# A change to a kernel

A Trainium2 kernel in Tile for eight cores. Each change is traced through the code before it is run; then its result is given, and at the end why.

## The inputs

From the reference program:

~~~python
kernel_name = 'mk_conv_attn_hybrid_d2_conv_nchw512_r2_e1adaa'
~~~

The reference program's inputs, by name, type and shape, before any split over the cores:

~~~text
x: bfloat16 [4, 256, 32, 32]
L0_conv_wk: bfloat16 [128, 256]
L0_conv_bk: bfloat16 [128]
L0_conv_wv: bfloat16 [128, 256]
L0_conv_bv: bfloat16 [128]
L0_conv_wq: bfloat16 [128, 256]
L0_conv_bq: bfloat16 [128]
L0_conv_wwg: bfloat16 [128, 128]
L0_conv_bn1_g: bfloat16 [128]
L0_conv_bn1_b: bfloat16 [128]
L0_conv_bn1_m: bfloat16 [128]
L0_conv_bn1_v: bfloat16 [128]
L0_conv_wout: bfloat16 [256, 128]
L0_conv_bout: bfloat16 [256]
L0_conv_bn2_g: bfloat16 [256]
L0_conv_bn2_b: bfloat16 [256]
L0_conv_bn2_m: bfloat16 [256]
L0_conv_bn2_v: bfloat16 [256]
L1_attn_w_qkv: bfloat16 [256, 768]
L1_attn_w_out: bfloat16 [256, 256]
L1_attn_b_out: bfloat16 [256]
L1_ffn_Wr: bfloat16 [256, 8]
L1_ffn_W1: bfloat16 [8, 256, 1024]
L1_ffn_b1: bfloat16 [8, 1024]
L1_ffn_W2: bfloat16 [8, 1024, 256]
L1_ffn_b2: bfloat16 [8, 256]
~~~

## The kernel

This version passes the check below. Parts that the changes do not touch are left out, as marked.

~~~python
import numpy as np
import ml_dtypes
import concourse.bass as bass
from concourse import mybir
from concourse.kernels.custom_comms.operand import get_peer_info
from concourse.libnrt import PhysicalAddress, logical_to_physical_core_id
BF = mybir.dt.bfloat16
F32 = mybir.dt.float32
F32R = mybir.dt.float32r
I32 = mybir.dt.int32
I16 = mybir.dt.int16
U32 = mybir.dt.uint32
AF = mybir.ActivationFunctionType
ALU = mybir.AluOpType
AX = mybir.AxisListType
ET = mybir.EngineType
def input_shard_spec():
    return {"x": (("core_a", "core_b"), None, None, None)}
def kernel(tc, ins, outs):
    nc = tc.nc
    out = outs[0]
    mm = nc.tensor.matmul
    V_, A_, G_ = nc.vector, nc.scalar, nc.gpsimd
# ... lines 24 to 37 left out
    ):
        names = iter(range(10 ** 6))
        def bank(b, shape=(128, 512), dtype=F32):
            return psum.tile(list(shape), dtype, name=f"b{b}_{next(names)}", offset=2048 * b)
        xf = ins["x"][0].rearrange("(g p) h w -> p g (h w)", p=128)
        xb = cp.tile([128, 2, 1024], BF, name="xb")
        cstt = cp.tile([128, 532], BF, name="cstt")
        wkvq = cp.tile([128, 3, 256], BF, name="wkvq")
        pra = cp.tile([2, 128], BF, name="pra")
        bkr = cp.tile([1, 128], BF, name="bkr")
        prb = cp.tile([16, 128], BF, name="prb")
        prc = cp.tile([80, 128], BF, name="prc")
        wout = cp.tile([128, 2, 128], BF, name="wout")
        wwg = cp.tile([128, 128], BF, name="wwg")
        wqkv = cp.tile([128, 2, 768], BF, name="wqkv")
        awo = cp.tile([128, 2, 256], BF, name="awo")
        wr = cp.tile([128, 2, 8], BF, name="wr")
        def row(k, n=1):
            return ins[k][:].rearrange("(g p) -> g p", g=n)
# ... lines 57 to 80 left out
        ident = cstt[:, 0:128]
        tri = cstt[:, 128:256]
        cen = cstt[:, 256:384]
        neg = cstt[:, 384:512]
        inv256 = cstt[:, 512:513]
        iota8 = cstt[:, 520:528]
        heads = cstt[:, 528:532]
        iota2 = cp.tile([128, 1024], I16, name="iota2")
        G_.iota(iota2[:], [[2, 1024]], base=0, channel_multiplier=0, allow_small_or_imprecise_dtypes=True)
        hb_pool = G_.partition_id() % 2
        onesb = cp.tile([128, 128], BF, name="onesb")
        V_.memset(onesb[:], 1.0)
        xg = [cp.tile([128, 1536], BF, name=f"xg{k}") for k in range(2)]
# ... lines 94 to 96 left out
        eps5 = cp.tile([128, 1], F32, name="eps5")
        V_.memset(eps5[:], 1e-5)
        ln16 = cp.tile([128, 1], F32, name="ln16")
        V_.memset(ln16[:], -float(np.log(16.0)))
        yes = [cp.tile([128, 2, 512], BF, name=f"ye{i}") for i in range(2)]
        for y_ in yes:
            V_.memset(y_[:], 0.0)
        W1 = wp.tile([128, 8, 2, 1024], BF, name="W1")
        W2 = wp.tile([128, 8, 8, 256], BF, name="W2")
        every = [[wp.tile([128, 8, 256], BF, name=f"every{c}{h}") for h in range(2)] for c in range(2)]
        tb = cp.tile([128, 2, 1024], BF, name="tb")
        tbo = cp.tile([128, 2, 512], BF, name="tbo")
        wc = cp.tile([128, 2, 768], BF, name="wc")
        wrc = cp.tile([128, 2, 2, 8], BF, name="wrc")
        prf = cp.tile([128, 96], F32, name="prf")
        bvq = cp.tile([128, 2], F32, name="bvq")
        QT = cp.tile([128, 2, 512], BF, name="QT")
        KT = cp.tile([128, 2, 1024], BF, name="KT")
        KTs = cp.tile([128, 256], BF, name="KTs")
        Vt = cp.tile([128, 8, 256], BF, name="Vt")
        OT = cp.tile([128, 2, 512], BF, name="OT")
        t2 = [cp.tile([128, 512], BF, name=f"t2{c}") for c in range(2)]
        sq2 = [cp.tile([128, 512], BF, name=f"sq2{c}") for c in range(2)]
# ... lines 120 to 124 left out
        ):
# ... lines 126 to 128 left out
            identr = sp.tile([128, 128], F32R, name="identr")
            G_.tensor_copy(identr[:], ident)
            wT = sp.tile([128, 3, 256], BF, name="wT")
            def wtrans(i, b):
                pt = bank(b, (128, 256), BF)
                for g in range(2):
                    nc.tensor.transpose(pt[:, g * 128:(g + 1) * 128], wkvq[:, i, g * 128:(g + 1) * 128], ident)
                V_.tensor_copy(wT[:, i], pt[:])
            vr = sp.tile([128, 1024], F32R, name="vr")
            qr = sp.tile([128, 1024], F32R, name="qr")
            def proj(i, s, b):
                pq = bank(b)
                for g in range(2):
                    mm(pq[:], lhsT=wT[:, i, g * 128:(g + 1) * 128], rhs=xb[:, g, s * 512:(s + 1) * 512], start=(g == 0), stop=(g == 1))
                return pq
# ... lines 144 to 157 left out
            kT = sp.tile([128, 8, 128], F32, name="kT")
# ... lines 159 to 161 left out
            def smm(nb):
                S = Ss[nb] = bank(Sb[nb % 3], (128, 1024))
                for s in range(2):
                    sl = slice(s * 512, s * 512 + 512)
                    mm(S[:, sl], lhsT=vr[:, nb * 128:(nb + 1) * 128], rhs=qr[:, sl], start=True, stop=True)
            def sexp(nb):
                nm = ep.tile([128, 1], F32, name="nm")
                V_.tensor_reduce(nm[:], Ss[nb][:], axis=AX.X, op=ALU.max, negate=True)
                E = ap_.tile([128, 1024], BF, tag="P", name="E")
                Z = ep.tile([128, 1], F32, name="Z")
                A_.activation(E[:], Ss[nb][:], AF.Exp, bias=nm[:], accum_out=Z[:])
                Es[nb] = (E, Z)
            def norm1(nb, eng=G_):
                rz = ep.tile([128, 1], F32, name="rz")
                V_.reciprocal(rz[:], Es[nb][1][:])
                ks = ep.tile([128, 128], BF, name="ks")
                eng.tensor_scalar(ks[:], kT[:, nb], rz[:], None, op0=ALU.mult)
                rzs[nb] = ks
            pks = {}
            def kproj(hf):
                pk = pks[hf] = bank(6 + hf, (128, 4, 128))
                mm(pk[:], lhsT=onesb[0:1, :], rhs=bkr[:].unsqueeze(1).to_broadcast([1, 4, 128]), start=True, stop=False)
                for j in range(4):
                    nb = hf * 4 + j
                    for g in range(2):
                        mm(pk[:, j], lhsT=xb[:, g, nb * 128:(nb + 1) * 128], rhs=wT[:, 0, g * 128:(g + 1) * 128], start=False, stop=(j == 3 and g == 1))
            def kcopy(hf):
                A_.copy(kT[:, hf * 4:hf * 4 + 4].rearrange("p a b -> p (a b)"), pks[hf][:].rearrange("p a b -> p (a b)"))
            def av1(nb):
                for s in range(2):
                    mm(pav[s][:], lhsT=rzs[nb][:], rhs=Es[nb][0][:, s * 512:(s + 1) * 512], start=(nb == 0), stop=(nb == 7))
            sv = cp.tile([128, 3], F32, name="sv")
            s1 = cp.tile([128, 1], F32, name="s1")
            s2 = cp.tile([128, 2], F32, name="s2")
            u = cp.tile([128, 1], F32, name="u")
            ub = cp.tile([128, 1], BF, name="ub")
            wos = sp.tile([128, 2, 128], BF, name="wos")
            wosT = sp.tile([128, 256], BF, name="wosT")
            woT = sp.tile([128, 256], BF, name="woT")
            wcmb = sp.tile([128, 256], BF, name="wcmb")
            bet0 = sp.tile([128, 2], F32, name="bet0")
            beta = sp.tile([128, 2], F32, name="beta")
            def prep1a():
                pp = bank(6, (128, 16), BF)
                nc.tensor.transpose(pp[:], prb[:], ident[0:16, 0:16])
                V_.tensor_copy(prf[:, 0:16], pp[:])
                G_.tensor_copy(sv[:, 0:1], prf[:, 3:4])
                G_.tensor_copy(sv[:, 1:3], prf[:, 12:14])
            def wload():
                G_.tensor_copy(W1[:, :, 0, 0:1], prf[:, 0:8].unsqueeze(2))
                G_.tensor_copy(W2[:, :, 0, 0:1], prf[:, 0:8].unsqueeze(2))
                for e in range(8):
                    nc.sync.dma_start(out=W1[:, e], in_=ins["L1_ffn_W1"][e].rearrange("(k p) h -> p k h", p=128))
                    nc.sync.dma_start(out=W2[:, e], in_=ins["L1_ffn_W2"][e].rearrange("(m p) c -> p m c", p=128))
            def prep1b():
                A_.activation(sv[:], sv[:], AF.Ln, bias=eps5[:])
                A_.activation(sv[:], sv[:], AF.Exp, scale=-0.5)
            def prep1c():
                V_.tensor_mul(s2[:], sv[:, 1:3], prf[:, 6:8])
                V_.tensor_mul(s1[:], sv[:, 0:1], prf[:, 0:1])
            def prep1d(g):
                G_.tensor_scalar(wos[:, g], wout[:, g], s2[:, g:g + 1], None, op0=ALU.mult)
            def prep1e():
                G_.tensor_mul(u[:], prf[:, 2:3], s1[:])
                G_.tensor_sub(ub[:], prf[:, 1:2], u[:])
                G_.tensor_sub(bet0[:], prf[:, 4:6], prf[:, 10:12])
                G_.tensor_mul(bet0[:], bet0[:], s2[:])
                G_.tensor_add(bet0[:], bet0[:], prf[:, 8:10])
            def centre(g, b, o, w, pt=None, q=0):
                pt = pt or bank(b)
                for k in range(2):
                    mm(pt[:, q:q + w], lhsT=(cen if k == g else neg), rhs=wqkv[:, k, o:o + w], start=(k == 0), stop=(k == 1))
                return pt
# ... lines 235 to 278 left out
            def residual(s):
                for g in range(2):
                    po[s, g] = bank(2 * s + g)
                    mm(po[s, g][:], lhsT=ident, rhs=xb[:, g, s * 512:(s + 1) * 512], start=True, stop=False)
# ... lines 283 to 301 left out
            av = [sp.tile([128, 512], BF, name=f"av{s}") for s in range(2)]
            A_.copy(av[0][:], pav[0][:])
            V_.tensor_copy(av[1][:], pav[1][:])
            sq = sp.tile([128, 2, 1024], BF, name="sq")
# ... lines 306 to 313 left out
            A_.activation(tb[:, 0, h1], po[1, 0][:], AF.Relu, bias=beta[:, 0:1])
            A_.activation(tb[:, 1, h1], po[1, 1][:], AF.Relu, bias=beta[:, 1:2])
            V_.tensor_mul(sq[:, :, h0], tb[:, :, h0], tb[:, :, h0])
            G_.tensor_copy(tbo[:], tb[:, :, bass.ds(hb_pool * 512, 512)])
            V_.tensor_mul(sq[:, :, h1], tb[:, :, h1], tb[:, :, h1])
            A_.copy(wc[:, 1, 0:512], c1[:])
            st = [bank(0, (128, 8)), bank(1, (128, 8))]
            rt = sp.tile([128, 8], F32, name="rt")
            rtr = sp.tile([128, 8], F32R, name="rtr")
            rtf = rtr[:].bitcast(F32)
            m2 = sp.tile([128, 8], F32, name="m2")
            def stats(i, src, s):
                for b in range(4 * s, 4 * s + 4):
                    for k in range(2):
                        mm(st[i][:, b:b + 1], lhsT=src[:, k, b * 128:(b + 1) * 128], rhs=inv256, start=(k == 0), stop=(k == 1))
            def kproj2(g, s, b):
                pk = bank(b)
                for k in range(2):
                    mm(pk[:], lhsT=wc[:, k, 256 + g * 128:256 + (g + 1) * 128], rhs=tb[:, k, s * 512:(s + 1) * 512], start=(k == 0), stop=(k == 1))
                return pk
            def qproj(g, b):
                pq = bank(b)
                for k in range(2):
                    mm(pq[:], lhsT=wc[:, k, g * 128:(g + 1) * 128], rhs=tbo[:, k], start=(k == 0), stop=(k == 1))
                return pq
            stats(0, tb, 0)
            stats(1, sq, 0)
            stats(0, tb, 1)
            stats(1, sq, 1)
            A_.activation(m2[:], st[0][:], AF.Square)
            V_.tensor_sub(rt[:], st[1][:], m2[:])
            V_.tensor_scalar(rt[:], rt[:], 0.0, None, op0=ALU.max)
            Ku = sp.tile([128, 1024], F32, name="Ku")
            Ku1 = sp.tile([128, 1024], F32, name="Ku1")
            Qu = sp.tile([128, 2, 512], F32, name="Qu")
            A_.activation(rt[:], rt[:], AF.Ln, bias=eps5[:])
            A_.activation(rtr[:], rt[:], AF.Exp, scale=-0.5)
            rt16 = cp.tile([128, 2], F32, name="rt16")
            A_.activation(rt16[:], rt[:, 0:2], AF.Exp, scale=-0.5, bias=ln16[:])
            pq0 = qproj(0, 4)
            V_.tensor_copy(Qu[:, 0], pq0[:])
            rto = sp.tile([128, 4], F32R, name="rto")
            V_.tensor_copy(rto[:], rtr[:, bass.ds(hb_dve * 4, 4)])
            pk0 = [kproj2(0, 0, 6), None]
            A_.copy(KT[:, 0, 0:256], pk0[0][:, 0:256])
            A_.copy(Ku[:, 256:512], pk0[0][:, 256:512])
            def qscale(b):
                qrep = bank(b)
                for b in range(4):
                    mm(qrep[:, b * 128:(b + 1) * 128], lhsT=rto[:, b:b + 1].to_broadcast([128, 128]), rhs=identr[:], start=True, stop=True)
                return qrep
            pk0[1] = kproj2(0, 1, 7)
            A_.copy(Ku[:, 512:1024], pk0[1][:])
            qrep = qscale(1)
            pk1 = [kproj2(1, 0, 0), None]
            A_.copy(Ku1[:, 0:512], pk1[0][:])
            V_.tensor_mul(QT[:, 0], Qu[:, 0], qrep[:])
            def krep(b):
                rep_ = bank(b, (128, 1024))
                for b in range(8):
                    mm(rep_[:, b * 128:(b + 1) * 128], lhsT=rtr[:, b:b + 1].to_broadcast([128, 128]), rhs=identr[:], start=True, stop=True)
                return rep_
            krs = []
            def k0scale():
                krs.append(krep(6))
                V_.tensor_mul(KT[:, 0, 256:1024], Ku[:, 256:1024], krs[0][:, 256:1024])
            def q1():
                pq = qproj(1, 1)
                V_.tensor_copy(Qu[:, 1], pq[:])
                V_.tensor_mul(QT[:, 1], Qu[:, 1], krs[0][:, bass.ds(hb_dve * 512, 512)])
            def prep5(b):
                pp = bank(b, (128, 80), BF)
                nc.tensor.transpose(pp[:], prc[:], ident[0:80, 0:80])
                V_.tensor_copy(prf[:, 16:96], pp[:])
            def prep6(b):
                pc = bank(b, (128, 16))
                for g in range(2):
                    for k in range(2):
                        mm(pc[:, g * 8:8 + g * 8], lhsT=(cen if k == g else neg), rhs=wr[:, k], start=(k == 0), stop=(k == 1))
                pcv = pc[:].rearrange("p (g e) -> p g e", g=2)
                V_.tensor_copy(wrc[:, :, 0], pcv)
                V_.tensor_tensor(wrc[:, :, 1], pcv, wrc[:, :, 0], op=ALU.subtract)
            def kg1(b):
                pk1[1] = kproj2(1, 1, b)
                V_.tensor_copy(Ku1[:, 512:1024], pk1[1][:])
            def k1scale():
                V_.tensor_mul(KT[:, 1], Ku1[:], krs[0][:])
                V_.tensor_mul(KTs[:], KT[:, 0, 0:256], krs[0][:, 0:256])
            def vstep(v, b):
                pv = bank(b, (128, 2, 256))
                for j in range(2):
                    for k in range(2):
                        mm(pv[:, j], lhsT=tb[:, k, (2 * v + j) * 128:(2 * v + j + 1) * 128], rhs=wc[:, k, 512:768], start=(k == 0), stop=(k == 1))
                V_.tensor_tensor(Vt[:, 2 * v:2 * v + 2], pv[:], rtf[:, 2 * v:2 * v + 2].unsqueeze(2).to_broadcast([128, 2, 256]), op=ALU.mult)
            for c in range(2):
                for h in range(2):
                    G_.memset(every[c][h][:, 1:8], 0.0)
            its = [(g, jb) for g in range(2) for jb in range(8)]
            Ps, acc = {}, {}
            slots = iter([4, 2] * 6 + [6, 4, 2] * 20)
            def scores(it):
                g, jb = it
                for pr in range(2):
                    S = bank(next(slots), (128, 2, 512))
                    for j in range(2):
                        h = pr * 2 + j
                        mm(S[:, j], lhsT=KT[32 * h:32 * h + 32, g, jb * 128:(jb + 1) * 128], rhs=QT[32 * h:32 * h + 32, g], start=True, stop=True)
                    P = ap_.tile([128, 2, 512], BF, tag="P", name="P")
                    A_.activation(P[:], S[:], AF.Exp, scale=(rt16[:, jb:jb + 1] if it in its[:2] else 1.0 / 16.0))
                    Ps[it, pr] = P
            def avs(it, prs=(0, 1)):
                g, jb = it
                if jb == 0 and 0 in prs:
                    acc[g] = [bank(0), bank(1)]
                a = acc[g]
                hh = [h for pr in prs for h in (2 * pr, 2 * pr + 1)]
                for h in hh:
                    mm(a[1][32 * h:32 * h + 32], lhsT=onesb[:, 0:32], rhs=Ps[it, h // 2][:, h % 2], start=(jb == 0), stop=(jb == 7), tile_position=(0, 32 * h))
                for h in hh:
                    mm(a[0][32 * h:32 * h + 32], lhsT=Vt[:, jb, g * 128 + 32 * h:g * 128 + 32 * h + 32], rhs=Ps[it, h // 2][:, h % 2], start=(jb == 0), stop=(jb == 7), tile_position=(0, 32 * h))
                if g == 1 and jb < 7:
                    for h in range(4):
                        mm(a[0][32 * h:32 * h + 32], lhsT=xg[0][:, 1024:1056], rhs=xg[0][:, 1024:1536], start=False, stop=False, tile_position=(0, 32 * h))
            rd = [ao_.tile([128, 512], F32, name=f"rd{g}") for g in range(2)]
            nu = ao_.tile([128, 512], F32, name="nu")
            dn = ao_.tile([128, 512], F32, name="dn")
            LIMIT = 60.0
            bnd = ao_.tile([128, 2, 2], F32, name="bnd")
            bprod = ao_.tile([128, 2], F32, name="bprod")
            bprb = ao_.tile([128, 2], BF, name="bprb")
            bmax = ao_.tile([1, 1], F32, name="bmax")
            flag = ao_.tile([1, 1], I32, name="flag")
            def bound_a():
                G_.tensor_copy(KT[:, 0, 0:256], KTs[:])
                for i, t, n in ((0, QT, 512), (1, KT, 1024)):
                    src, w = sq[:, :, 0:n], n
                    V_.tensor_scalar(src.bitcast(I16), t[:].bitcast(I16), 0x7FFF, None, op0=ALU.bitwise_and)
                    while w > 128:
                        w //= 2
                        V_.tensor_max(src[:, :, 0:w], src[:, :, 0:w], src[:, :, w:2 * w])
                    V_.tensor_reduce(bnd[:, i], src[:, :, 0:w], axis=AX.X, op=ALU.max)
                V_.tensor_mul(bprod[:], bnd[:, 0], bnd[:, 1])
                V_.tensor_copy(bprb[:], bprod[:])
            def bound_b():
                pb = bank(next(slots), (1, 8))
                for g in range(2):
                    mm(pb[:, 4 * g:4 * g + 4], lhsT=bprb[:, g:g + 1], rhs=heads, start=True, stop=True)
                V_.tensor_reduce(bmax[:], pb[:], axis=AX.X, op=ALU.max)
                V_.tensor_scalar(flag[:], bmax[:], 16.0 * LIMIT, None, op0=ALU.is_gt)
            def norm_g0():
                V_.tensor_copy(dn[:], acc[0][1][:])
                V_.tensor_copy(nu[:], acc[0][0][:])
                V_.reciprocal(rd[0][:], dn[:])
                V_.tensor_mul(OT[:, 0], nu[:], rd[0][:])
            def exact_attention():
                QTf = QT[:].rearrange("p g n -> p (g n)")
                KTf = KT[:].rearrange("p g n -> p (g n)")
                OTf = OT[:].rearrange("p g n -> p (g n)")
                with tc.For_i(0, 8, 1) as it:
                    g = it // 4
                    po_ = bank(by, (128, 128))
                    xq = ao_.tile([128, 128], BF, name="xq")
                    xk = ap_.tile([128, 1024], BF, tag="P", name="xk")
                    xv = ap_.tile([128, 8, 128], BF, tag="P", name="xv")
                    V_.tensor_copy(xq[:], QTf[:, bass.ds(it * 128, 128)])
                    V_.tensor_copy(xk[:], KTf[:, bass.ds(g * 1024, 1024)])
                    V_.tensor_copy(xv[:], Vt[:, :, bass.ds(g * 128, 128)])
                    for h in range(4):
                        hp = slice(32 * h, 32 * h + 32)
                        S = bank(bx, (128, 1024))
                        for s in range(2):
                            mm(S[:, s * 512:(s + 1) * 512], lhsT=xq[hp, :], rhs=xk[hp, s * 512:(s + 1) * 512], start=True, stop=True)
                        nm = ao_.tile([128, 1], F32, name="xnm")
                        V_.tensor_reduce(nm[:], S[:], axis=AX.X, op=ALU.max, negate=True)
                        V_.tensor_scalar(nm[:], nm[:], 1.0 / 16.0, None, op0=ALU.mult)
                        E = ap_.tile([128, 1024], BF, tag="P", name="xE")
                        Z = ao_.tile([128, 1], F32, name="xZ")
                        A_.activation(E[:], S[:], AF.Exp, scale=1.0 / 16.0, bias=nm[:], accum_out=Z[:])
                        V_.reciprocal(Z[:], Z[:])
                        V_.tensor_scalar(E[:], E[:], Z[:], None, op0=ALU.mult)
                        pt = bank(by + 1, (128, 8, 128), BF)
                        for j in range(8):
                            nc.tensor.transpose(pt[:, j], E[:, j * 128:(j + 1) * 128], ident)
                        EtT = ap_.tile([128, 8, 128], BF, tag="P", name="xT")
                        V_.tensor_copy(EtT[:], pt[:])
                        for j in range(8):
                            mm(po_[hp], lhsT=xv[:, j, 32 * h:32 * h + 32], rhs=EtT[:, j], start=(j == 0), stop=(j == 7), tile_position=(0, 32 * h))
                    V_.tensor_copy(OTf[:, bass.ds(it * 128, 128)], po_[:])
            scores(its[0])
            k0scale()
            vstep(0, 0)
# ... lines 505 to 515 left out
            def drain(n):
                while len(pend) > n:
                    p = pend.pop(0)
                    avs(p)
                    if p == (0, 7):
                        norm_g0()
            for i, it in enumerate(its[5:], 5):
                drain(max(4 - max(i - 5, 0), 2 if i < 13 else 1))
                scores(it)
                pend.append(it)
                if i == 6:
                    b = next(slots)
                    prep5(b)
                    prep6(b + 1)
                    bound_a()
                if i == 9:
                    bound_b()
            drain(2)
            _, (fl,) = nc.values_load_multi_w_load_instructions(
                flag[0:1, :], engines=[ET.PE, ET.Activation, ET.DVE, ET.Pool, ET.SP], min_val=0, max_val=1, skip_runtime_bounds_check_because="a comparison gives 0 or 1")
            b0 = next(slots)
            po2 = [bank(b0), bank(b0 + 1)]
            bx, by = [b for b in (2, 4, 6) if b != b0]
            def outproj_a():
                for c in range(2):
                    mm(po2[c][:], lhsT=ident, rhs=tbo[:, c], start=True, stop=False)
                    mm(po2[c][:], lhsT=awo[:, 0, c * 128:(c + 1) * 128], rhs=OT[:, 0], start=False, stop=False)
            def outproj_b(s):
                sl = slice(s * 256, s * 256 + 256)
                for c in range(2):
                    mm(po2[c][:, sl], lhsT=awo[:, 1, c * 128:(c + 1) * 128], rhs=OT[:, 1, sl], start=False, stop=(s == 1))
            with tc.If(fl) as cmp:
                avs(its[-2])
                avs(its[-1])
# ... lines 550 to 553 left out
            with cmp.Else():
# ... lines 555 to 559 left out
                for s in range(2):
                    sl = slice(s * 256, s * 256 + 256)
                    A_.activation(rd[1][:, sl], rd[1][:, sl], AF.Exp, scale=-1.0)
                    V_.tensor_mul(OT[:, 1, sl], acc[1][0][:, sl], rd[1][:, sl])
                    outproj_b(s)
            A_.activation(t2[0][:], po2[0][:], AF.Identity, bias=prf[:, 14:15])
            V_.tensor_scalar(t2[1][:], po2[1][:], prf[:, 15:16], None, op0=ALU.add)
            A_.activation(sq2[0][:], t2[0][:], AF.Square)
            V_.tensor_mul(sq2[1][:], t2[1][:], t2[1][:])
        with tc.sbuf_pool(name="qp", bufs=1) as qp, tc.sbuf_pool(name="l2p", bufs=1) as lp:
            z2t = [qp.tile([128, 256], BF, name=f"z2t{c}") for c in range(4)]
            Pd = [qp.tile([128, 1024], BF, name=f"Pd{c}") for c in range(4)]
            yT = qp.tile([128, 2, 1536], BF, name="yT")
            G = [qp.tile([128, 2, 512], BF, name=f"G{i}") for i in range(4)]
            regs = qp.tile([128, 16], I32, name="regs")
            regsd = qp.tile([128, 16], I32, name="regsd")
            if True:
                def warm(t, n, w=512):
                    for _ in range(n):
                        mm(t[:, 0:w], lhsT=onesb[:], rhs=xg[0][:, 1024:1024 + w], start=True, stop=True)
                dummy = bank(0)
                warm(dummy, 6, 128)
                pl = bank(5, (128, 4, 8))
                for c in range(4):
                    n = 0
                    for k in range(2):
                        for hl in range(2):
                            mm(pl[:, c], lhsT=t2[k][:, c * 128:(c + 1) * 128], rhs=wrc[:, k, hl], start=(n == 0), stop=(n == 3))
                            n += 1
                ptr = bank(4, (128, 4, 256), BF)
                for c in range(4):
                    for k in range(2):
                        nc.tensor.transpose(ptr[:, c, k * 128:(k + 1) * 128], t2[k][:, c * 128:(c + 1) * 128], ident)
                st2 = bank(6, (128, 2, 4))
                for i, src in ((0, t2), (1, sq2)):
                    for c in range(4):
                        for k in range(2):
                            mm(st2[:, i, c:c + 1], lhsT=src[k][:, c * 128:(c + 1) * 128], rhs=inv256, start=(k == 0), stop=(k == 1))
                mx = lp.tile([128, 4, 8], F32, name="mx")
                ix = lp.tile([128, 4, 8], U32, name="ix")
                for c in range(4):
                    V_.max(mx[:, c], pl[:, c])
                for c in range(4):
                    V_.max_index(ix[:, c], mx[:, c], pl[:, c])
                oh = lp.tile([128, 2, 4, 8], BF, name="oh")
                gt = lp.tile([128, 2, 4, 8], BF, name="gt")
                i8 = iota8.unsqueeze(1).to_broadcast([128, 4, 8])
                for i in range(2):
                    V_.tensor_tensor(oh[:, i], i8, ix[:, :, i:i + 1].to_broadcast([128, 4, 8]), op=ALU.is_equal)
                for i in range(2):
                    V_.tensor_tensor(gt[:, i], i8, ix[:, :, i:i + 1].to_broadcast([128, 4, 8]), op=ALU.is_gt)
                sd = lp.tile([128, 2, 4, 8], BF, name="sd")
                V_.tensor_add(sd[:, 0], oh[:, 0], oh[:, 1])
                V_.tensor_add(gt[:, 0], gt[:, 0], gt[:, 1])
                pr = bank(7, (128, 4, 8))
                sel, lts = sd[:, 0], gt[:, 0]
                warm(dummy, 4, 128)
                prf_ = pr[:].rearrange("p a b -> p (a b)")
                for c in range(4):
                    mm(pr[:], lhsT=onesb[:], rhs=lts[:, c:c + 1].to_broadcast([128, 4, 8]), start=(c == 0), stop=False)
                for c in range(4):
                    mm(pr[:, c], lhsT=tri, rhs=sel[:, c], start=False, stop=(c == 3))
                    if c < 3:
                        mm(pr[:, c + 1:4], lhsT=onesb[:], rhs=sel[:, c:c + 1].to_broadcast([128, 3 - c, 8]), start=False, stop=False)
                pc = bank(5, (128, 2, 8))
                for i, src in ((0, sel), (1, lts)):
                    for c in range(4):
                        mm(pc[:, i], lhsT=onesb[:], rhs=src[:, c], start=(c == 0), stop=(c == 3))
                warm(dummy, 5)
                V_.tensor_sub(sd[:, 1], oh[:, 0], oh[:, 1])
                rs = lp.tile([128, 4], F32, name="rs")
                ed = lp.tile([128, 4], F32, name="ed")
                A_.activation(rs[:], st2[:, 0], AF.Square)
                V_.tensor_sub(rs[:], st2[:, 1], rs[:])
                V_.tensor_sub(ed[:], mx[:, :, 1], mx[:, :, 0])
                V_.tensor_scalar(rs[:], rs[:], 0.0, None, op0=ALU.max)
                A_.activation(rs[:], rs[:], AF.Ln, bias=eps5[:])
                A_.activation(rs[:], rs[:], AF.Exp, scale=-0.5)
                pp = lp.tile([128, 2, 4, 8], F32, name="pp")
                psd = lp.tile([128, 2, 4], F32, name="psd")
                V_.tensor_tensor(pp[:], sd[:], pr[:].unsqueeze(1).to_broadcast([128, 2, 4, 8]), op=ALU.mult)
                nb_ = lp.tile([128, 4], F32, name="nb")
                V_.scalar_tensor_tensor(nb_[:], in0=st2[:, 0], scalar=-1.0, in1=rs[:], op0=ALU.mult, op1=ALU.mult)
                V_.tensor_reduce(psd[:], pp[:], axis=AX.X, op=ALU.add)
                for c in (0, 1):
                    A_.activation(z2t[c][:], ptr[:, c], AF.Identity, scale=rs[:, c:c + 1], bias=nb_[:, c:c + 1])
                Pa = lp.tile([128, 3, 1024], I16, name="Pa")
                Pb = lp.tile([128, 2, 1024], BF, name="Pb")
                for c in (1, 2, 3):
                    A_.activation(Pa[:, c - 1], iota2[:], AF.Abs, scale=-1.0, bias=psd[:, 0, c:c + 1])
                V_.tensor_mul(ed[:], ed[:], rs[:])
                p2 = lp.tile([128, 2, 4], F32, name="p2")
                V_.tensor_add(p2[:, 0], psd[:, 0], psd[:, 1])
                V_.tensor_sub(p2[:, 1], psd[:, 0], psd[:, 1])
                pab = lp.tile([128, 4], F32, name="pab")
                V_.scalar_tensor_tensor(pab[:], in0=psd[:, 1], scalar=-1.0, in1=psd[:, 1], op0=ALU.mult, op1=ALU.max)
                px = [bank(i) for i in range(4)]
                A_.activation(ed[:], ed[:], AF.Exp)
                gwarm = lp.tile([128, 4], F32, name="gwarm")
                A_.activation(gwarm[:], ed[:], AF.Gelu)
                for i in range(2):
                    V_.tensor_scalar(Pb[:, i], iota2[:], p2[:, i, 0:1], None, op0=ALU.is_equal)
                V_.tensor_add(Pd[0][:], Pb[:, 0], Pb[:, 1])
                V_.tensor_scalar(regs[:, 0:8], pc[:, 0], 1.0, None, op0=ALU.max)
                V_.tensor_copy(regs[:, 8:16], pc[:, 1])
                def disp(c):
                    for i in range(4):
                        mm(px[i][:], lhsT=z2t[c][:, (i % 2) * 128:(i % 2) * 128 + 128], rhs=Pd[c][:, (i // 2) * 512:(i // 2) * 512 + 512], start=(c == 0), stop=(c == 3))
                disp(0)
                V_.tensor_scalar(Pd[1][:], Pa[:, 0], pab[:, 1:2], None, op0=ALU.is_equal)
                for c in (2, 3):
                    V_.tensor_scalar(z2t[c][:], ptr[:, c], rs[:, c:c + 1], nb_[:, c:c + 1], op0=ALU.mult, op1=ALU.add)
                disp(1)
                for c in (2, 3):
                    V_.tensor_scalar(Pd[c][:], Pa[:, c - 1], pab[:, c:c + 1], None, op0=ALU.is_equal)
                    disp(c)
                g01 = lp.tile([128, 2, 4], F32, name="g01")
                V_.tensor_scalar(g01[:, 0], ed[:], 1.0, None, op0=ALU.add)
                V_.reciprocal(g01[:, 0], g01[:, 0])
                V_.tensor_mul(g01[:, 1], ed[:], g01[:, 0])
                Pg = [lp.tile([128, 1024], BF, name=f"Pg{c}") for c in range(4)]
                def pgate(c):
                    Pg0 = lp.tile([128, 1024], BF, name="Pg_a")
                    Pg1 = lp.tile([128, 1024], BF, name="Pg_b")
                    yield lambda: V_.tensor_scalar(Pg0[:], iota2[:], p2[:, 0, c:c + 1], g01[:, 0, c:c + 1], op0=ALU.is_equal, op1=ALU.mult)
                    yield lambda: V_.tensor_scalar(Pg1[:], iota2[:], p2[:, 1, c:c + 1], g01[:, 1, c:c + 1], op0=ALU.is_equal, op1=ALU.mult)
                    yield lambda: V_.tensor_add(Pg[c][:], Pg0[:], Pg1[:])
                pieces = [f for c in range(4) for f in pgate(c)]
                pieces.pop(0)()
                pieces.pop(0)()
                for s in range(2):
                    A_.copy(xg[0][:, s * 512:(s + 1) * 512], px[2 * s][:])
                    V_.tensor_copy(xg[1][:, s * 512:(s + 1) * 512], px[2 * s + 1][:])
                V_.tensor_copy(regsd[:], regs[:])
            NOCHK = "counts and prefix sums of 1024 routed pairs lie in 0..1024"
# ... lines 695 to 698 left out
            yS = [lp.tile([128, 2, 256], BF, name=f"yS{i}") for i in range(4)]
            with (
                tc.sbuf_pool(name="fp", bufs=2) as fp,
            ):
                srs, xes, hs = {}, {}, {}
                hbank = iter([4, 5, 6, 7] * 40)
                def setup(e):
                    srs[e] = {}
                    for nm_, eng, vv in (("pe", nc.tensor, vals), ("act", nc.scalar, vals), ("dve", nc.vector, vald)):
                        r = eng.shape_register(e)
                        eng.move_shape([r], [[(1, vv[e]), (1, 1), (1, 1), (1, 1)]])
                        srs[e][nm_] = r
                    hs[e] = [fp.tile([128, 512], BF, name=f"h{m}") for m in range(8)]
                def xload(e):
                    xes[e] = fp.tile([128, 2, 512], BF, name="xe", bufs=3)
                    for k in range(2):
                        V_.tensor_copy(xes[e][:, k], xg[k][:, bass.ds(vald[8 + e], 512)])
                def w1(e, m):
                    pe, act = srs[e]["pe"], srs[e]["act"]
                    ph = bank(next(hbank))
                    for k in range(2):
                        mm(ph[:].shape_from_register(pe), lhsT=W1[:, e, k, m * 128:(m + 1) * 128],
                           rhs=(xg[k][:, 0:512] if e == 0 else xes[e][:, k]).shape_from_register(pe), start=(k == 0), stop=(k == 1))
                    A_.activation(hs[e][m][:].shape_from_register(act), ph[:].shape_from_register(act), AF.Gelu, bias=prf[:, 16 + e * 8 + m:17 + e * 8 + m])
                pys = {}
                def w2(e, c, m):
                    pe, dv = srs[e]["pe"], srs[e]["dve"]
                    if m == 0:
                        pys[c] = bank(c)
                    py = pys[c]
                    mm(py[:].shape_from_register(pe), lhsT=W2[:, e, m, c * 128:(c + 1) * 128],
                       rhs=hs[e][m][:].shape_from_register(pe), start=(m == 0), stop=(m == 7))
                    if m == 7:
                        V_.tensor_scalar(yes[e % 2][:, c].shape_from_register(dv), py[:].shape_from_register(dv), prf[:, 80 + 2 * e + c:81 + 2 * e + c], None, op0=ALU.add)
                    if m == 7 and c == 1:
                        eng, vv = (G_, vals) if e < 6 else (V_, vald)
                        eng.tensor_copy(yT[:, :, bass.ds(vv[8 + e], 512)], yes[e % 2][:])
                def gfill(i):
                    pg = bank(next(hbank), (128, 2, 512), BF)
                    for j in range(2):
                        for c in range(4):
                            nc.tensor.transpose(pg[:, j, c * 128:(c + 1) * 128], Pg[c][:, (2 * i + j) * 128:(2 * i + j + 1) * 128], ident)
                    V_.tensor_copy(G[i][:], pg[:])
                setup(0)
# ... lines 743 to 760 left out
                for i in range(4):
                    pt = bank(next(hbank), (128, 2, 256), BF)
                    for j in range(2):
                        for c in range(2):
                            nc.tensor.transpose(pt[:, j, c * 128:(c + 1) * 128], yT[:, c, (2 * i + j) * 128:(2 * i + j + 1) * 128], ident)
                    if i % 2 == 0:
                        A_.copy(yS[i][:], pt[:])
                    else:
                        V_.tensor_copy(yS[i][:], pt[:])
                for h in range(2):
                    hs_ = slice(h * 256, h * 256 + 256)
                    for c in range(2):
                        pf = bank(c + 2 * h, (128, 256))
                        for i in range(8):
                            mm(pf[:], lhsT=yS[i // 2][:, i % 2, c * 128:(c + 1) * 128], rhs=G[i // 2][:, i % 2, hs_], start=(i == 0), stop=(i == 7))
                        V_.tensor_add(every[c][h][:, 0], pf[:], t2[c][:, hs_])
            ov = out[:, :, :, :].rearrange("b (g p) (s q h) w -> g q p b s (h w)", p=128, s=2, q=2)
            pieces = [(c, h) for h in range(2) for c in range(2)]
# ... lines 779 to 783 left out
                    def route(a, b):
                        return get_peer_info(PhysicalAddress.from_phys(logical_to_physical_core_id(a)), PhysicalAddress.from_phys(logical_to_physical_core_id(b)))
# ... lines 786 to 799 left out
~~~

## The check

Each version is built for the chip and then run in the instruction-level simulator with its race detector on. The run must end, and the outputs must be finite and agree with the reference within bounds. A version can fail by a data race, a semaphore race, a deadlock, NaN or inf, wrong values, a read of memory that it has not written, or a refusal by the build. The simulator fills memory that was never written with NaN and refuses most reads of bytes that still belong to an earlier tile. Tile gives a tile its slot at its first write; tiles of one tag take their slots in the order in which the code first writes them, while other ready work may be reordered; a deadlock over slots is found when the kernel is built.

## Change 1, to the kernel above

~~~diff
--- before.py
+++ after.py
@@ -471,7 +471,7 @@
                 OTf = OT[:].rearrange("p g n -> p (g n)")
                 with tc.For_i(0, 8, 1) as it:
                     g = it // 4
-                    po_ = bank(by, (128, 128))
+                    po_ = po2b[0][0][:, 0:128]
                     xq = ao_.tile([128, 128], BF, name="xq")
                     xk = ap_.tile([128, 1024], BF, tag="P", name="xk")
                     xv = ap_.tile([128, 8, 128], BF, tag="P", name="xv")
@@ -480,7 +480,7 @@
                     V_.tensor_copy(xv[:], Vt[:, :, bass.ds(g * 128, 128)])
                     for h in range(4):
                         hp = slice(32 * h, 32 * h + 32)
-                        S = bank(bx, (128, 1024))
+                        S = bank(6, (128, 1024))
                         for s in range(2):
                             mm(S[:, s * 512:(s + 1) * 512], lhsT=xq[hp, :], rhs=xk[hp, s * 512:(s + 1) * 512], start=True, stop=True)
                         nm = ao_.tile([128, 1], F32, name="xnm")
@@ -491,14 +491,14 @@
                         A_.activation(E[:], S[:], AF.Exp, scale=1.0 / 16.0, bias=nm[:], accum_out=Z[:])
                         V_.reciprocal(Z[:], Z[:])
                         V_.tensor_scalar(E[:], E[:], Z[:], None, op0=ALU.mult)
-                        pt = bank(by + 1, (128, 8, 128), BF)
+                        pt = po2b[1][0][:].bitcast(BF).rearrange("p (a b) -> p a b", a=8)
                         for j in range(8):
                             nc.tensor.transpose(pt[:, j], E[:, j * 128:(j + 1) * 128], ident)
                         EtT = ap_.tile([128, 8, 128], BF, tag="P", name="xT")
-                        V_.tensor_copy(EtT[:], pt[:])
+                        V_.tensor_copy(EtT[:], pt)
                         for j in range(8):
                             mm(po_[hp], lhsT=xv[:, j, 32 * h:32 * h + 32], rhs=EtT[:, j], start=(j == 0), stop=(j == 7), tile_position=(0, 32 * h))
-                    V_.tensor_copy(OTf[:, bass.ds(it * 128, 128)], po_[:])
+                    V_.tensor_copy(OTf[:, bass.ds(it * 128, 128)], po_)
             scores(its[0])
             k0scale()
             vstep(0, 0)
@@ -528,22 +528,24 @@
                     prep5(b)
                     prep6(b + 1)
                     bound_a()
-                if i == 9:
+                if i == 11:
                     bound_b()
             drain(2)
             _, (fl,) = nc.values_load_multi_w_load_instructions(
                 flag[0:1, :], engines=[ET.PE, ET.Activation, ET.DVE, ET.Pool, ET.SP], min_val=0, max_val=1, skip_runtime_bounds_check_because="a comparison gives 0 or 1")
-            b0 = next(slots)
-            po2 = [bank(b0), bank(b0 + 1)]
-            bx, by = [b for b in (2, 4, 6) if b != b0]
+            b0, b1 = next(slots), next(slots)
+            po2b = [[bank(b + c) for c in range(2)] for b in (b0, b1)]
+            po2 = [[t[:, 0:256] for t in row_] for row_ in po2b]
             def outproj_a():
-                for c in range(2):
-                    mm(po2[c][:], lhsT=ident, rhs=tbo[:, c], start=True, stop=False)
-                    mm(po2[c][:], lhsT=awo[:, 0, c * 128:(c + 1) * 128], rhs=OT[:, 0], start=False, stop=False)
+                for s in range(2):
+                    sl = slice(s * 256, s * 256 + 256)
+                    for c in range(2):
+                        mm(po2[s][c], lhsT=ident, rhs=tbo[:, c, sl], start=True, stop=False)
+                        mm(po2[s][c], lhsT=awo[:, 0, c * 128:(c + 1) * 128], rhs=OT[:, 0, sl], start=False, stop=False)
             def outproj_b(s):
                 sl = slice(s * 256, s * 256 + 256)
                 for c in range(2):
-                    mm(po2[c][:, sl], lhsT=awo[:, 1, c * 128:(c + 1) * 128], rhs=OT[:, 1, sl], start=False, stop=(s == 1))
+                    mm(po2[s][c], lhsT=awo[:, 1, c * 128:(c + 1) * 128], rhs=OT[:, 1, sl], start=False, stop=True)
             with tc.If(fl) as cmp:
                 avs(its[-2])
                 avs(its[-1])
@@ -562,8 +564,10 @@
                     A_.activation(rd[1][:, sl], rd[1][:, sl], AF.Exp, scale=-1.0)
                     V_.tensor_mul(OT[:, 1, sl], acc[1][0][:, sl], rd[1][:, sl])
                     outproj_b(s)
-            A_.activation(t2[0][:], po2[0][:], AF.Identity, bias=prf[:, 14:15])
-            V_.tensor_scalar(t2[1][:], po2[1][:], prf[:, 15:16], None, op0=ALU.add)
+            for s in range(2):
+                sl = slice(s * 256, s * 256 + 256)
+                A_.activation(t2[0][:, sl], po2[s][0], AF.Identity, bias=prf[:, 14:15])
+                V_.tensor_scalar(t2[1][:, sl], po2[s][1], prf[:, 15:16], None, op0=ALU.add)
             A_.activation(sq2[0][:], t2[0][:], AF.Square)
             V_.tensor_mul(sq2[1][:], t2[1][:], t2[1][:])
         with tc.sbuf_pool(name="qp", bufs=1) as qp, tc.sbuf_pool(name="l2p", bufs=1) as lp:
@@ -577,101 +581,109 @@
                 def warm(t, n, w=512):
                     for _ in range(n):
                         mm(t[:, 0:w], lhsT=onesb[:], rhs=xg[0][:, 1024:1024 + w], start=True, stop=True)
-                dummy = bank(0)
-                warm(dummy, 6, 128)
-                pl = bank(5, (128, 4, 8))
+                dummy = bank(2)
+                pl = bank(6, (128, 4, 8))
                 for c in range(4):
                     n = 0
                     for k in range(2):
                         for hl in range(2):
                             mm(pl[:, c], lhsT=t2[k][:, c * 128:(c + 1) * 128], rhs=wrc[:, k, hl], start=(n == 0), stop=(n == 3))
                             n += 1
-                ptr = bank(4, (128, 4, 256), BF)
+                stm = bank(0, (128, 4))
+                stq = bank(1, (128, 4))
+                ptr = bank(7, (128, 4, 256), BF)
+                def stat2(st_, src):
+                    for c in range(4):
+                        for k in range(2):
+                            mm(st_[:, c:c + 1], lhsT=src[k][:, c * 128:(c + 1) * 128], rhs=inv256, start=(k == 0), stop=(k == 1))
+                stat2(stm, t2)
+                stat2(stq, sq2)
                 for c in range(4):
                     for k in range(2):
                         nc.tensor.transpose(ptr[:, c, k * 128:(k + 1) * 128], t2[k][:, c * 128:(c + 1) * 128], ident)
-                st2 = bank(6, (128, 2, 4))
-                for i, src in ((0, t2), (1, sq2)):
-                    for c in range(4):
-                        for k in range(2):
-                            mm(st2[:, i, c:c + 1], lhsT=src[k][:, c * 128:(c + 1) * 128], rhs=inv256, start=(k == 0), stop=(k == 1))
                 mx = lp.tile([128, 4, 8], F32, name="mx")
                 ix = lp.tile([128, 4, 8], U32, name="ix")
                 for c in range(4):
                     V_.max(mx[:, c], pl[:, c])
                 for c in range(4):
                     V_.max_index(ix[:, c], mx[:, c], pl[:, c])
-                oh = lp.tile([128, 2, 4, 8], BF, name="oh")
-                gt = lp.tile([128, 2, 4, 8], BF, name="gt")
-                i8 = iota8.unsqueeze(1).to_broadcast([128, 4, 8])
-                for i in range(2):
-                    V_.tensor_tensor(oh[:, i], i8, ix[:, :, i:i + 1].to_broadcast([128, 4, 8]), op=ALU.is_equal)
-                for i in range(2):
-                    V_.tensor_tensor(gt[:, i], i8, ix[:, :, i:i + 1].to_broadcast([128, 4, 8]), op=ALU.is_gt)
-                sd = lp.tile([128, 2, 4, 8], BF, name="sd")
-                V_.tensor_add(sd[:, 0], oh[:, 0], oh[:, 1])
-                V_.tensor_add(gt[:, 0], gt[:, 0], gt[:, 1])
-                pr = bank(7, (128, 4, 8))
-                sel, lts = sd[:, 0], gt[:, 0]
+                og = lp.tile([128, 2, 2, 4, 8], BF, name="og")
+                ogs = lp.tile([128, 2, 4, 8], BF, name="ogs")
+                i8 = iota8.unsqueeze(1).unsqueeze(1).to_broadcast([128, 2, 4, 8])
+                ix2 = ix[:, :, 0:2].rearrange("p c i -> p i c").unsqueeze(3).to_broadcast([128, 2, 4, 8])
+                V_.tensor_tensor(og[:, 0], i8, ix2, op=ALU.is_equal)
+                V_.tensor_tensor(og[:, 1], i8, ix2, op=ALU.is_gt)
+                V_.tensor_add(ogs[:], og[:, :, 0], og[:, :, 1])
+                sel, lts = ogs[:, 0], ogs[:, 1]
+                pr = bank(4, (128, 4, 8))
                 warm(dummy, 4, 128)
-                prf_ = pr[:].rearrange("p a b -> p (a b)")
                 for c in range(4):
                     mm(pr[:], lhsT=onesb[:], rhs=lts[:, c:c + 1].to_broadcast([128, 4, 8]), start=(c == 0), stop=False)
-                for c in range(4):
-                    mm(pr[:, c], lhsT=tri, rhs=sel[:, c], start=False, stop=(c == 3))
-                    if c < 3:
-                        mm(pr[:, c + 1:4], lhsT=onesb[:], rhs=sel[:, c:c + 1].to_broadcast([128, 3 - c, 8]), start=False, stop=False)
+                for c in range(3):
+                    mm(pr[:, c + 1:4], lhsT=onesb[:], rhs=sel[:, c:c + 1].to_broadcast([128, 3 - c, 8]), start=False, stop=False)
+                mm(pr[:], lhsT=tri, rhs=sel[:], start=False, stop=True)
                 pc = bank(5, (128, 2, 8))
                 for i, src in ((0, sel), (1, lts)):
                     for c in range(4):
                         mm(pc[:, i], lhsT=onesb[:], rhs=src[:, c], start=(c == 0), stop=(c == 3))
                 warm(dummy, 5)
-                V_.tensor_sub(sd[:, 1], oh[:, 0], oh[:, 1])
+                sd1 = lp.tile([128, 4, 8], BF, name="sd1")
+                V_.tensor_sub(sd1[:], og[:, 0, 0], og[:, 0, 1])
                 rs = lp.tile([128, 4], F32, name="rs")
                 ed = lp.tile([128, 4], F32, name="ed")
-                A_.activation(rs[:], st2[:, 0], AF.Square)
-                V_.tensor_sub(rs[:], st2[:, 1], rs[:])
-                V_.tensor_sub(ed[:], mx[:, :, 1], mx[:, :, 0])
+                A_.activation(rs[:], stm[:], AF.Square)
+                V_.tensor_sub(rs[:], stq[:], rs[:])
                 V_.tensor_scalar(rs[:], rs[:], 0.0, None, op0=ALU.max)
                 A_.activation(rs[:], rs[:], AF.Ln, bias=eps5[:])
                 A_.activation(rs[:], rs[:], AF.Exp, scale=-0.5)
                 pp = lp.tile([128, 2, 4, 8], F32, name="pp")
                 psd = lp.tile([128, 2, 4], F32, name="psd")
-                V_.tensor_tensor(pp[:], sd[:], pr[:].unsqueeze(1).to_broadcast([128, 2, 4, 8]), op=ALU.mult)
+                V_.tensor_tensor(pp[:, 0], sel, pr[:], op=ALU.mult)
+                V_.tensor_tensor(pp[:, 1], sd1[:], pr[:], op=ALU.mult)
+                V_.tensor_reduce(psd[:], pp[:], axis=AX.X, op=ALU.add)
                 nb_ = lp.tile([128, 4], F32, name="nb")
-                V_.scalar_tensor_tensor(nb_[:], in0=st2[:, 0], scalar=-1.0, in1=rs[:], op0=ALU.mult, op1=ALU.mult)
-                V_.tensor_reduce(psd[:], pp[:], axis=AX.X, op=ALU.add)
-                for c in (0, 1):
-                    A_.activation(z2t[c][:], ptr[:, c], AF.Identity, scale=rs[:, c:c + 1], bias=nb_[:, c:c + 1])
-                Pa = lp.tile([128, 3, 1024], I16, name="Pa")
-                Pb = lp.tile([128, 2, 1024], BF, name="Pb")
-                for c in (1, 2, 3):
-                    A_.activation(Pa[:, c - 1], iota2[:], AF.Abs, scale=-1.0, bias=psd[:, 0, c:c + 1])
-                V_.tensor_mul(ed[:], ed[:], rs[:])
+                pab = lp.tile([128, 4], F32, name="pab")
                 p2 = lp.tile([128, 2, 4], F32, name="p2")
+                V_.scalar_tensor_tensor(pab[:], in0=psd[:, 1], scalar=-1.0, in1=psd[:, 1], op0=ALU.mult, op1=ALU.max)
                 V_.tensor_add(p2[:, 0], psd[:, 0], psd[:, 1])
                 V_.tensor_sub(p2[:, 1], psd[:, 0], psd[:, 1])
-                pab = lp.tile([128, 4], F32, name="pab")
-                V_.scalar_tensor_tensor(pab[:], in0=psd[:, 1], scalar=-1.0, in1=psd[:, 1], op0=ALU.mult, op1=ALU.max)
+                V_.scalar_tensor_tensor(nb_[:], in0=stm[:], scalar=-1.0, in1=rs[:], op0=ALU.mult, op1=ALU.mult)
+                V_.tensor_sub(ed[:], mx[:, :, 1], mx[:, :, 0])
+                V_.tensor_mul(ed[:], ed[:], rs[:])
+                Pa = [lp.tile([128, 1024], I16, name=f"Pa{c}") for c in range(3)]
+                Pb = lp.tile([128, 2, 1024], BF, name="Pb")
+                def z2(c):
+                    A_.activation(z2t[c][:], ptr[:, c], AF.Identity, scale=rs[:, c:c + 1], bias=nb_[:, c:c + 1])
+                def slot_abs(c, sl=slice(0, 1024)):
+                    A_.activation(Pa[c][:, sl], iota2[:, sl], AF.Abs, scale=-1.0, bias=psd[:, 0, c:c + 1])
+                def slot_eq(c, sl=slice(0, 1024)):
+                    V_.tensor_scalar(Pd[c][:, sl], Pa[c][:, sl], pab[:, c:c + 1], None, op0=ALU.is_equal)
+                hv = [slice(0, 512), slice(512, 1024)]
+                slot_abs(0, hv[0])
+                z2(0)
+                slot_abs(0, hv[1])
+                z2(1)
+                slot_abs(1)
+                z2(2)
+                slot_abs(2)
+                z2(3)
                 px = [bank(i) for i in range(4)]
                 A_.activation(ed[:], ed[:], AF.Exp)
                 gwarm = lp.tile([128, 4], F32, name="gwarm")
                 A_.activation(gwarm[:], ed[:], AF.Gelu)
-                for i in range(2):
-                    V_.tensor_scalar(Pb[:, i], iota2[:], p2[:, i, 0:1], None, op0=ALU.is_equal)
-                V_.tensor_add(Pd[0][:], Pb[:, 0], Pb[:, 1])
+                slot_eq(0, hv[0])
                 V_.tensor_scalar(regs[:, 0:8], pc[:, 0], 1.0, None, op0=ALU.max)
                 V_.tensor_copy(regs[:, 8:16], pc[:, 1])
+                slot_eq(0, hv[1])
+                for i in range(2):
+                    V_.tensor_scalar(Pb[:, i], iota2[:], p2[:, i, 3:4], None, op0=ALU.is_equal)
+                slot_eq(1)
+                V_.tensor_add(Pd[3][:], Pb[:, 0], Pb[:, 1])
+                slot_eq(2)
                 def disp(c):
                     for i in range(4):
-                        mm(px[i][:], lhsT=z2t[c][:, (i % 2) * 128:(i % 2) * 128 + 128], rhs=Pd[c][:, (i // 2) * 512:(i // 2) * 512 + 512], start=(c == 0), stop=(c == 3))
-                disp(0)
-                V_.tensor_scalar(Pd[1][:], Pa[:, 0], pab[:, 1:2], None, op0=ALU.is_equal)
-                for c in (2, 3):
-                    V_.tensor_scalar(z2t[c][:], ptr[:, c], rs[:, c:c + 1], nb_[:, c:c + 1], op0=ALU.mult, op1=ALU.add)
-                disp(1)
-                for c in (2, 3):
-                    V_.tensor_scalar(Pd[c][:], Pa[:, c - 1], pab[:, c:c + 1], None, op0=ALU.is_equal)
+                        mm(px[i][:], lhsT=z2t[c][:, (i % 2) * 128:(i % 2) * 128 + 128], rhs=Pd[c][:, (i // 2) * 512:(i // 2) * 512 + 512], start=(c == 0), stop=(c == 2))
+                for c in (0, 1, 3, 2):
                     disp(c)
                 g01 = lp.tile([128, 2, 4], F32, name="g01")
                 V_.tensor_scalar(g01[:, 0], ed[:], 1.0, None, op0=ALU.add)
~~~

### Trace

1. Hunks in order.
 - `exact_attention`: `po_` becomes columns 0:128 of `po2b[0][0]`, `S` becomes `bank(6, (128, 1024))`, and `pt` becomes a bf16 view of `po2b[1][0]`.
 - `bound_b()` moves from `i == 9` to `i == 11`.
 - The output projection takes two slots, four banks, and one 256-column group per bank. `bx, by` go away.
 - `t2` is evacuated in halves.
 - Routing: `dummy` moves to bank 2, `pl` to 6, `ptr` to 7 and `pr` to 4. `st2` is split into `stm` (bank 0) and `stq` (bank 1). `oh`/`gt`/`sd` become `og`/`ogs`/`sd1`.
 - Dispatch: `Pa` becomes three tiles, chunk 3 uses `Pb`, all `z2t` go to ScalarE, and the `disp` order becomes 0, 1, 3, 2.

2. Which banks do `b0, b1` get? The iterator is `[4, 2] * 6 + [6, 4, 2] * 20`. Each `scores` takes two, so 16 items take 32. `i == 6` takes one and `bound_b` one, giving 34 before `b0`. Index 34 is position 22 of the second part, and 22 mod 3 = 1, so bank 4. Index 35 gives bank 2. Thus `po2b` holds banks 4,5 and 2,3, and the hard-coded `bank(6, (128, 1024))` holds 6,7. `acc[1]` holds 0,1. All eight banks are disjoint. Lines 505 to 515 are left out and could draw further slots. The printed form `[4, 2] * 6` matches six score calls kept off 6,7 while `krs[0]` lives there.

3. Does moving `bound_b` break the flag? The loop runs i = 5..15, so i = 11 occurs. `flag` is written there, and the register load comes after `drain(2)`. `bprb` was written in `bound_a` at i = 6. The slot order for i = 10 and 11 shifts by one place, and the total of 34 is unchanged. The flag still has its writer.

4. Exact branch, first trip. `po_[hp]` for h = 0..3 writes quadrants 0 to 3 of bank 4, each with `start=(j == 0)`. The Trainium skill's PSUM page states that `first_mm` clears bits only in the bank and quadrants written, so h = 1 does not disturb h = 0. `pt` is 512 fp32 = 2048 bytes = 1024 bf16, and `a=8` gives [128, 8, 128]. Each transpose writes 128 even, aligned bf16 elements, matching the input dtype of `E`. `EtT` reads all 1024, all written.
 The bitcast changes element size, which the other printed bitcasts do not. The sizes divide evenly, and nothing printed opposes it.
 Does the scratch use spoil the projection? `outproj_a` begins each region with `start=True`, overwriting columns 0:256. Its call in the If branch is in lines 550 to 553, not printed; it must follow attention because it reads `OT[:, 0]`. Columns 256:512 are never read as projection.

5. Projection groups. For s = 0, bank 4 receives ident with `tbo[:, 0, 0:256]` (`start=True`), then `awo[:, 0]` with `OT[:, 0, 0:256]`, then `awo[:, 1]` in `outproj_b(0)` with `stop=True`. Bank 5 does c = 1. For s = 1, banks 2 and 3 do the same with 256:512. One group per bank means no first matmul clears another's bits. The halves evacuate into `t2[c][:, sl]`, and s = 0 and 1 cover 512 columns before the full `sq2` reads. Values are unchanged.

6. Bank reuse in routing. `pl` (6) and `ptr` (7) follow the bank-6 score tile, whose exp readers precede them. `stm` and `stq` follow `acc[1]`, read in the branch by `V_.tensor_mul(OT[:, 1, sl], acc[1][0]...)` and the normaliser. `dummy` (2) follows `po2b[1][0]`, read by `t2[0]`; `pr` (4) and `pc` (5) follow `po2b[0]`. `ptr` is 4·256·2 = 2048 bytes, one bank.
 Then `px` takes 0..3. `px[0]` needs `stm` finished: its last reader is the `nb_` instruction, before `disp(0)` and not dependent on `px`. `stq` ends at the `rs` subtraction, and `dummy` ends at `warm(dummy, 5)`. No tile waits on something written after its successor, so no cycle forms.

7. Are the one-hot operands legal and correct? `i8` is [128, 2, 4, 8] with zero steps on i and c. `ix2` has free steps [1, 2], [8, 4], [0, 8], three free dimensions, and the skill's scalar-operand page gives the tensor-tensor layout three 3-D patterns, with partitions counted separately. `og[:, 0]` and `og[:, 1]` are contiguous writes of 64 elements. `ogs[:, 0]` = eq0 + eq1 and `ogs[:, 1]` = gt0 + gt1, as `sel` and `lts` were. Bf16 holds 0, 1, 2 exactly.

8. Prefix sums. `pr` opens with `lts` at c = 0 over all 32 columns. Then c = 0 adds to chunks 1:4, c = 1 to 2:4, c = 2 to 3:4. Finally `tri` on `sel[:]` covers all four chunks. This equals the former per-chunk form; the bits are set everywhere by the first matmul, so everything accumulates. `pc` is unchanged in content.

9. Positions. `psd0` = p0 + p1 and `psd1` = p0 − p1. Chunk c uses |2i − psd0| == |psd1|, solved by i = p0 or p1. Chunks 0, 1, 2 use `Pa[c]`, `psd[:, 0, c]` and `pab[:, c]`, with indices agreeing. Chunk 3 uses `p2[:, i, 3:4]`, equal to 2·p0 and 2·p1. `Pa` tile 0 is filled in two halves, and `slot_eq(0, hv[0])` and `hv[1]` cover all 1024 columns. Pd[0..3] and z2t[0..3] all have writers before their `disp`. Order 0, 1, 3, 2 has `start` at 0 and `stop` at 2, first and last. Values reach at most 2048, safe in int16.

10. PSUM input count on VectorE: `stq` with `rs`, `stm` with `rs`, `sel` or `sd1` with `pr` each have one PSUM input. `ed` uses `mx` in SBUF and is multiplied by `rs` after its write. The exp and `g01` follow. No printed reader of `st2`, `sd`, `oh` or `gt` remains; `prf_` had none.

11. Weighing: the riskiest new access is scratch use of `po2b[0][0]` and `po2b[1][0]`, first written inside the dynamic loop, beside hard-coded bank 6. The slot count (4, then 2) and `start=True` in `outproj_a` close it. Residual doubt lies in the unprinted branch lines and the size-changing bitcast. No fault follows from the printed lines, so the forecast is a pass.

Verdict before the run: it passes the check (chance of passing: 81 in 100).

### Result

The version passed the check.

## Why change 1 passed

A near version deadlocked:

~~~text
concourse.bass_interp.DeadlockException: Deadlock detected!
Tile b1_90_997 (needed by I-967, BassTileLoopBlock from kernel.py::472) is waiting for a slot of tag 'offset=2048 bytes=2048 bufs=1 align_bytes=32' of pool 'pp' (bufs=1); all of that tag's slots are held by b1_72_807.
If the tiles on a line above must be live at the same time, raise bufs= for their tag or give some of them another tag.
If tiles on the same bytes must be live at the same time, give one of them other bytes, for example with offset= or a larger ring window.
Core 0, ins I-1107, InstMatmult from kernel.py::542 deadlocked waiting for instruction I-967, BassTileLoopBlock from kernel.py::472 to start in instruction I-1107
[cut]
~~~

From that version to this one (the hunks that bear on the fault; one other is left out):

~~~diff
--- before.py
+++ after.py
@@ -472,5 +472,5 @@
                 with tc.For_i(0, 8, 1) as it:
                     g = it // 4
-                    po_ = bank(0, (128, 128))
+                    po_ = po2b[0][0][:, 0:128]
                     xq = ao_.tile([128, 128], BF, name="xq")
                     xk = ap_.tile([128, 1024], BF, tag="P", name="xk")
@@ -492,12 +492,12 @@
                         V_.reciprocal(Z[:], Z[:])
                         V_.tensor_scalar(E[:], E[:], Z[:], None, op0=ALU.mult)
-                        pt = bank(1, (128, 8, 128), BF)
+                        pt = po2b[1][0][:].bitcast(BF).rearrange("p (a b) -> p a b", a=8)
                         for j in range(8):
                             nc.tensor.transpose(pt[:, j], E[:, j * 128:(j + 1) * 128], ident)
                         EtT = ap_.tile([128, 8, 128], BF, tag="P", name="xT")
-                        V_.tensor_copy(EtT[:], pt[:])
+                        V_.tensor_copy(EtT[:], pt)
                         for j in range(8):
                             mm(po_[hp], lhsT=xv[:, j, 32 * h:32 * h + 32], rhs=EtT[:, j], start=(j == 0), stop=(j == 7), tile_position=(0, 32 * h))
-                    V_.tensor_copy(OTf[:, bass.ds(it * 128, 128)], po_[:])
+                    V_.tensor_copy(OTf[:, bass.ds(it * 128, 128)], po_)
             scores(its[0])
             k0scale()
@@ -535,15 +535,16 @@
                 flag[0:1, :], engines=[ET.PE, ET.Activation, ET.DVE, ET.Pool, ET.SP], min_val=0, max_val=1, skip_runtime_bounds_check_because="a comparison gives 0 or 1")
             b0, b1 = next(slots), next(slots)
-            po2 = [[bank(b + c, (128, 256)) for c in range(2)] for b in (b0, b1)]
+            po2b = [[bank(b + c) for c in range(2)] for b in (b0, b1)]
+            po2 = [[t[:, 0:256] for t in row_] for row_ in po2b]
             def outproj_a():
                 for s in range(2):
                     sl = slice(s * 256, s * 256 + 256)
                     for c in range(2):
-                        mm(po2[s][c][:], lhsT=ident, rhs=tbo[:, c, sl], start=True, stop=False)
-                        mm(po2[s][c][:], lhsT=awo[:, 0, c * 128:(c + 1) * 128], rhs=OT[:, 0, sl], start=False, stop=False)
+                        mm(po2[s][c], lhsT=ident, rhs=tbo[:, c, sl], start=True, stop=False)
+                        mm(po2[s][c], lhsT=awo[:, 0, c * 128:(c + 1) * 128], rhs=OT[:, 0, sl], start=False, stop=False)
             def outproj_b(s):
                 sl = slice(s * 256, s * 256 + 256)
                 for c in range(2):
-                    mm(po2[s][c][:], lhsT=awo[:, 1, c * 128:(c + 1) * 128], rhs=OT[:, 1, sl], start=False, stop=True)
+                    mm(po2[s][c], lhsT=awo[:, 1, c * 128:(c + 1) * 128], rhs=OT[:, 1, sl], start=False, stop=True)
             with tc.If(fl) as cmp:
                 avs(its[-2])
~~~

The easiest place to break was slot ownership in the exact branch, which needs three bank groups while `acc[1]` still holds banks 0 and 1. A tile keeps its slot until every access is done, and the Else arm reads `acc[1][0]` in `V_.tensor_mul(OT[:, 1, sl], acc[1][0][:, sl], rd[1][:, sl])`, written after the If arm, which by the flag is the arm that holds the loop. The call of `exact_attention` and the Else arm's reader of `acc[1][1]` are in left-out lines.

The near version wrote `po_ = bank(0, (128, 128))` and `pt = bank(1, (128, 8, 128), BF)`. Its message says `b1_90_997`, needed by the `BassTileLoopBlock`, waits for the slot at offset 2048 held by `b1_72_807`. The first is `pt`, the only bank 1 tile in the loop. The second is `acc[1][1]`: the 17 names between 72 and 90 are ten score tiles for i = 11 to 15, one for `bound_b`, four for `po2`, then `po_` and `S`. An `InstMatmult` at line 542, the first in `outproj_a`, waited in turn for the loop. The message does not name a bank 0 tile.

In this version `po_ = po2b[0][0][:, 0:128]` and `pt = po2b[1][0][:].bitcast(BF)...` are views of tiles that the projection needs anyway, on banks 4 and 2 by the printed draws. `S` takes bank 6, whose last score reader comes before the branch. So the loop asks for no slot that a later arm still holds. Scratch values left in the views do no harm: `outproj_a` restarts each 256-column region with `start=True`.

On a chip. No chip run of this version is shown, and a pass in the simulator leaves that open.

The trace in hindsight. The forecast was right. Step 2 decided it: `acc[1]` on 0,1, `po2b` on 4,5 and 2,3, and the scores on 6,7 are disjoint. Its recount holds: 34 draws, then 22 mod 3 = 1 gives bank 4 and 23 mod 3 = 2 gives bank 2, provided the left-out lines draw only the eight for the scores of `its[1]` to `its[4]`. The trace gave no account of why the loop may not take banks 0 and 1: it stated disjointness but did not ask which tiles stay held by reads in the other arm. The pass settles the size-changing bitcast for the builder; whether the simulated run entered the exact arm is not shown. Step 4's place for `outproj_a` in the If arm rested on left-out lines.

To carry over. When scratch inside a loop in one arm of a branch takes a fixed PSUM bank, list the tiles on that bank that are written before the branch and still used in either arm or after it; reusing a tile that is needed anyway asks for no new slot.
